# A change to a kernel

A Trainium2 kernel in Tile. Each change is traced through the code before it is run; then its result is given, and at the end why.

## The inputs

From the reference program:

~~~python
kernel_name = 'mk_hybrid_d1_jaxref_r4_5baa11'
~~~

The reference program's inputs, by name, type and shape:

~~~text
L0_attn_a_x: float32 [1, 4096, 256]
L0_attn_a_Wi: float32 [256, 256]
L0_attn_a_bi: float32 [256]
L0_attn_a_Wf: float32 [256, 256]
L0_attn_a_bf: float32 [256]
L0_attn_a_Wo: float32 [256, 256]
L0_attn_a_bo: float32 [256]
L0_attn_a_Ws: float32 [256, 256]
L0_attn_a_bs: float32 [256]
L0_attn_a_gamma: float32 [256]
L0_attn_a_beta: float32 [256]
L0_attn_b_Wq: float32 [256, 256]
L0_attn_b_bq: float32 [256]
L0_attn_b_Wk: float32 [256, 256]
L0_attn_b_bk: float32 [256]
L0_attn_b_Wv: float32 [256, 256]
L0_attn_b_bv: float32 [256]
L0_attn_b_Wo: float32 [256, 256]
L0_attn_b_bo: float32 [256]
L0_ffn_W_r: float32 [256, 256]
L0_ffn_W_k: float32 [256, 256]
L0_ffn_W_v: float32 [256, 256]
L0_ffn_mu_r: float32 [256]
L0_ffn_mu_k: float32 [256]
~~~

## The kernel

This version passes the check below.

~~~python
from contextlib import ExitStack
import numpy as np
import concourse.bass as bass
import concourse.tile as tile
from concourse import mybir
from concourse.masks import make_identity
from concourse._compat import with_exitstack
F32 = mybir.dt.float32
F32R = mybir.dt.float32r
BF16 = mybir.dt.bfloat16
AF = mybir.ActivationFunctionType
ALU = mybir.AluOpType
AX = mybir.AxisListType
PSUM = bass.MemoryType.PSUM
DRAM = bass.MemoryType.DRAM
P = 128
T = 4096
D = 256
NB = 8
QB = 512
HB = 256
HD = 16
NG = 4
EPS = 1e-5
NEG = -3e38
RINGS = 6, 6
SETS = 2, 3
LEAD = 160
RATE = 1.25
FIRST = [0], [1, 2, 3], [4, 5, 6]
LAG = 8
VW = 16 * (HD + 1) + 15
@with_exitstack
def hybrid_kernel(ctx: ExitStack, tc: tile.TileContext, x, w_s4, w_ffn, w_att, cvec, rvec, out):
    nc = tc.nc
    consts = ctx.enter_context(tc.tile_pool(name="consts", bufs=1))
    dram = ctx.enter_context(tc.tile_pool(name="dram", bufs=1, space=DRAM))
    small = ctx.enter_context(tc.tile_pool(name="small", bufs=2))
    att = ctx.enter_context(tc.tile_pool(name="att", bufs=1))
    psum = ctx.enter_context(tc.tile_pool(name="psum", bufs=1, space=PSUM))
    BI, BF, BO, BS, MUR, MUK, BQ, BK = range(8)
    GAM, BET, BV, BOA = range(4)
    WI, WF, WO, WS = range(4)
    WR, WK, WV = range(3)
    AQ, AK, AV, AO = range(4)
    nh = QB // HB * NB
    nj = HB // P
    kd = [dram.tile([8, 2, 48, QB], F32, name=f"kd{b}") for b in range(NB)]
    qd = [dram.tile([8, 2, 48, QB], F32, name=f"qd{b}") for b in range(NB)]
    vd = [dram.tile([P, 4, VW], F32, name=f"vd{b}") for b in range(NB)]
    x2d = [dram.tile([P, nj, D], F32, name=f"x2d{h}") for h in range(nh)]
    od = [dram.tile([P, 4, D], F32, name=f"od{b}") for b in range(NB)]
    turns = {"st": FIRST[0], "mx": FIRST[1], "o": [7], "dense": [5, 6, 0, 3, 1, 4, 2]}
    taken = dict.fromkeys(turns, 0)
    def bank(who, shape, name):
        i = turns[who][taken[who] % len(turns[who])]
        taken[who] += 1
        return psum.tile(shape, F32, tag=f"b{i}", name=name)
    def set_turns(who, banks):
        turns[who], taken[who] = banks, 0
    ident = consts.tile([P, P], F32, name="ident")
    make_identity(nc, ident)
    cv = consts.tile([P, 8, 2], F32, name="cv")
    nc.scalar.dma_start(cv, cvec)
    rv = consts.tile([P, 4, D], F32, name="rv")
    hb = consts.tile([P, 3, 2], F32, name="hb")
    nc.vector.tensor_scalar(hb, cv[:, 0:3, :], 0.5, None, ALU.mult)
    omu = consts.tile([P, 2, 2], F32, name="omu")
    nc.vector.tensor_scalar(omu, cv[:, MUR:MUK + 1, :], -1.0, 1.0, ALU.mult, ALU.add)
    mhalf = consts.tile([P, 4], F32, name="mhalf")
    nc.gpsimd.memset(mhalf, -0.5)
    carry = [consts.tile([P, 2, 1], F32, name=f"carry{i}") for i in range(2)]
    for t in carry:
        nc.gpsimd.memset(t, 0.0)
    ident_bf = consts.tile([P, P], BF16, name="ident_bf")
    nc.vector.tensor_copy(ident_bf, ident)
    mask_bf = consts.tile([P, P], BF16, name="mask_bf")
    nc.gpsimd.memset(mask_bf, 0.0)
    nc.gpsimd.affine_select(mask_bf, mask_bf, [[-1, P]], ALU.is_ge, NEG, base=0, channel_multiplier=1)
    class Dense:
        def __init__(self, work, bufs):
            self.work, self.bufs = work, bufs
        def tile(self, shape, tag, name, dtype=F32):
            return self.work.tile(shape, dtype, tag=tag, bufs=self.bufs.get(tag, 1), name=name)
        def parts(self, tag, n):
            return self.tile([P, 2, 2, HB], tag, f"{tag}_{n}", F32R)
        def split_weights(self, pool, src, name, eng):
            hi = pool.tile([P, 2, D], F32R, name=f"{name}_hi")
            lo = pool.tile([P, 2, D], F32R, name=f"{name}_lo")
            raw = self.tile([P, 2, D], "u", f"{name}_raw")
            eng.dma_start(raw, src)
            nc.scalar.copy(hi, raw)
            nc.gpsimd.tensor_tensor(lo, raw, hi.bitcast(F32), ALU.subtract)
            return hi, lo
        def normalise(self, dst, src, n):
            mv = small.tile([P, nj, 2], F32, tag=f"mv{n[0]}", name=f"mv_{n}")
            for j in range(nj):
                st = small.tile([P, 6], F32, tag=f"st{n[0]}", name=f"st_{n}_{j}")
                nc.vector.bn_stats(st, src[:, j])
                nc.vector.bn_aggr(mv[:, j], st)
            rs = small.tile([P, nj], F32, tag=f"rs{n[0]}", name=f"rs_{n}")
            nc.gpsimd.tensor_scalar(rs, mv[:, :, 1], EPS, None, ALU.add)
            nc.gpsimd.tensor_tensor(rs, rs, mhalf[:, 0:nj], ALU.pow)
            nm = small.tile([P, nj], F32, tag=f"nm{n[0]}", name=f"nm_{n}")
            nc.vector.scalar_tensor_tensor(nm, mv[:, :, 0], -1.0, rs, ALU.mult, ALU.mult)
            for j in range(nj):
                nc.scalar.activation(dst[:, j], src[:, j], AF.Identity, bias=nm[:, j:j + 1], scale=rs[:, j:j + 1])
        def turn(self, src, n):
            ps = bank("dense", [P, 2, HB], f"tp_{n}")
            for c in range(2):
                for j in range(nj):
                    nc.tensor.transpose(ps[:, c, j * P:(j + 1) * P], src[:, j, c * P:(c + 1) * P], ident)
            return ps
        def split(self, t, src, eng):
            nc.scalar.copy(t[:, 0], src)
            eng.tensor_tensor(t[:, 1], src, t[:, 0].bitcast(F32), ALU.subtract)
        def turn_split(self, src, tag, n):
            t = self.parts(tag, n)
            self.split(t, self.turn(src, n), nc.vector)
            return t
        def project(self, w, t, n):
            ps = bank("dense", [P, 2, HB], f"pj_{n}")
            terms = [(a, b, c) for c in range(2) for a, b in ((0, 0), (1, 0), (0, 1))]
            for e in range(2):
                for i, (a, b, c) in enumerate(terms):
                    nc.tensor.matmul(ps[:, e], w[a][:, c, e * P:(e + 1) * P], t[:, b, c], start=(i == 0), stop=(i == 5))
            return ps
        def project_tok(self, t, w, n):
            ps = bank("dense", [P, nj, D], f"pt_{n}")
            terms = [(a, b, c) for c in range(2) for a, b in ((0, 0), (1, 0), (0, 1))]
            for j in range(nj):
                for k, (a, b, c) in enumerate(terms):
                    nc.tensor.matmul(ps[:, j], t[:, b, c, j * P:(j + 1) * P], w[a][:, c], start=(k == 0), stop=(k == 5))
            return ps
        def ffn(self, dst, src, which, w, n):
            u = self.tile([P, nj, D], "u", f"fu_{n}")
            self.normalise(u, src, f"f{n}")
            ut = self.tile([P, 2, HB + 1], "fut", f"fut_{n}")
            nc.gpsimd.tensor_copy(ut[:, :, 0:1], carry[which])
            nc.scalar.copy(ut[:, :, 1:HB + 1], self.turn(u, f"f{n}"))
            yield
            nc.gpsimd.tensor_copy(carry[which], ut[:, :, HB:HB + 1])
            mixed = {}
            for m in (1, 0):
                mx = self.tile([P, 2, HB], "mx", f"mx{m}_{n}")
                for c in range(2):
                    nc.scalar.activation(mx[:, c], ut[:, c, 0:HB], AF.Copy, scale=omu[:, m, c:c + 1])
                    nc.vector.scalar_tensor_tensor(mx[:, c], ut[:, c, 1:HB + 1], cv[:, MUR + m, c:c + 1], mx[:, c],
                                                   ALU.mult, ALU.add)
                mixed[m] = self.parts(f"mix{m}", n)
                self.split(mixed[m], mx, nc.gpsimd)
            ps = self.project(w[WK], mixed[1], f"k{n}")
            k = self.tile([P, 2, HB], "k", f"k_{n}")
            nc.scalar.activation(k, ps, AF.Relu)
            nc.vector.tensor_tensor(k, k, k, ALU.mult)
            ka = self.parts("ka", n)
            self.split(ka, k, nc.vector)
            yield
            ps = self.project_tok(mixed[0], w[WR], f"r{n}")
            r = self.tile([P, nj, D], "r", f"r_{n}")
            nc.scalar.activation(r, ps, AF.Tanh, scale=0.5)
            yield
            ps = self.project_tok(ka, w[WV], f"v{n}")
            nc.vector.scalar_tensor_tensor(r, r, 1.0, ps, ALU.add, ALU.mult)
            nc.vector.scalar_tensor_tensor(dst, r, 0.5, src, ALU.mult, ALU.add)
            yield
    def alternate(streams):
        streams = list(streams)
        while streams:
            for s in list(streams):
                try:
                    next(s)
                    yield
                except StopIteration:
                    streams.remove(s)
    ring, sets = [], []
    def add_tiles(pool, nring, nsets):
        for _ in range(nsets):
            i = add_tiles.sets
            add_tiles.sets += 1
            qs = [pool.tile([P, QB], F32R, name=f"q{i}{h}") for h in range(4)]
            for t in qs:
                nc.gpsimd.memset(t.bitcast(F32), 0.0)
            sets.append(qs)
        for _ in range(nring):
            i = add_tiles.ring
            add_tiles.ring += 1
            kt = pool.tile([P, 2, QB], F32R, name=f"kr{i}")
            nc.gpsimd.memset(kt.bitcast(F32), 0.0)
            nc.gpsimd.memset(kt[0:2].bitcast(F32), 1.0)
            nc.gpsimd.memset(kt[64:66].bitcast(F32), 1.0)
            ring.append((kt, pool.tile([P, 4, 83], F32, name=f"vr{i}")))
    add_tiles.sets = add_tiles.ring = 0
    mst = [att.tile([P, 4, 32], F32, name=f"mst{i}") for i in range(2)]
    units = [(g, b) for g in range(NG) for b in range(NB)]
    kv, qset = {}, {}
    pieces = {"n": 0}
    ready = {}
    state = {"lead": 0, "loaded": 0, "max": -1, "main": -1, "credit": 0.0, "fill": 0.0, "ahead": False}
    last_pe = [None]
    later = []
    def in_turn(ins):
        if last_pe[0] is not None:
            tc.add_manual_dep(ins.ins, last_pe[0].ins.name, mybir.DependencyInfo(
                mybir.DependencyClass.NoSync, mybir.DependencyReason.DATA), reason="in_turn")
        last_pe[0] = ins
    def load_ahead():
        while state["loaded"] < len(units):
            g, b = units[state["loaded"]]
            if b not in ready or not ring or not sets:
                return
            kt, v = kv[g, b] = ring.pop(0)
            for half in range(2):
                nc.sync.dma_start(kt[64 * half + 2:64 * half + 50].bitcast(F32),
                                  kd[b][2 * g:2 * g + 2, half].rearrange("a r t -> r a t"))
            qs = qset[g, b] = sets.pop(0)
            for h in range(4):
                r0 = 64 * (h % 2)
                nc.gpsimd.memset(qs[h][r0:r0 + 2].bitcast(F32), 0.0)
                nc.sync.dma_start(qs[h][r0 + 2:r0 + 50].bitcast(F32), qd[b][2 * g + h // 2, h % 2])
            nc.sync.dma_start(v, vd[b][:, :, 68 * g:68 * g + 83])
            state["loaded"] += 1
    def unit_max(g, b):
        n = f"{g}{b}"
        qs = qset[g, b]
        mp = small.tile([P, 16, 8], F32, tag="mp", name=f"mp{n}")
        for h in range(4):
            for j in range(4):
                q = qs[h][:, j * P:(j + 1) * P]
                for c in range(b + 1):
                    ps = bank("mx", [P, QB], f"mx{n}_{h}_{j}_{c}")
                    keys = kv[g, c][0][:, h // 2]
                    w = QB
                    if c < b:
                        in_turn(nc.tensor.matmul(ps, q, keys, start=True, stop=True))
                    else:
                        w = (j + 1) * P
                        w2 = max(w, 256)
                        in_turn(nc.tensor.matmul(ps[:, 0:w2], q, keys[:, 0:w2], start=True, stop=False))
                        in_turn(nc.tensor.matmul(ps[:, w - P:w], ident_bf, mask_bf, start=False, stop=True))
                    nc.vector.tensor_reduce(mp[:, 4 * j + h, c:c + 1], ps[:, 0:w], AX.X, ALU.max)
                    yield
        m = small.tile([P, 4, 4], F32, tag="m", name=f"m{n}")
        nc.vector.tensor_reduce(m.rearrange("p a b -> p (a b)"), mp[:, :, 0:b + 1], AX.X, ALU.max)
        ms = mst[units.index((g, b)) % 2]
        hi = small.tile([P, 4, 4], F32R, tag="mhi", name=f"mhi{n}")
        nc.vector.tensor_scalar(hi, m, -1.0, None, ALU.mult)
        nc.vector.tensor_copy(ms[:, :, 0:8:2], hi.bitcast(F32))
        nc.vector.scalar_tensor_tensor(ms[:, :, 1:8:2], m, -1.0, hi.bitcast(F32), ALU.mult, ALU.subtract)
        def finish():
            pt = bank("mx", [P, QB], f"mt{n}")
            for j in range(4):
                in_turn(nc.tensor.transpose(pt[0:32, j * P:(j + 1) * P], ms[:, j], ident))
            mr = small.tile([8, QB], F32R, tag="mr", bufs=1, name=f"mr{n}")
            nc.scalar.copy(mr, pt[0:8])
            for h in range(4):
                r0 = 64 * (h % 2)
                nc.sync.dma_start(qs[h][r0:r0 + 2].bitcast(F32), mr[2 * h:2 * h + 2].bitcast(F32))
        later.append([6, (g, b), finish])
    def all_max():
        for i, (g, b) in enumerate(units):
            while state["loaded"] <= i or (not state["ahead"] and pieces["n"] < ready[b] + LAG):
                yield False
            for _ in unit_max(g, b):
                yield True
            state["max"] = i
    stream = all_max()
    def search(n):
        for _ in range(n):
            more = next(stream, False)
            state["lead"] += more
            if not more:
                return False
        return True
    def pass_time(upto=None):
        for item in list(later):
            item[0] -= 1
            if item[0] <= 0 or item[1] == upto:
                later.remove(item)
                item[2]()
    fillers = []
    front_pools, back_pools = ExitStack(), ExitStack()
    late = {}
    def widen():
        if not late:
            front_pools.close()
            late["more"] = back_pools.enter_context(tc.tile_pool(name="more", bufs=1, reuse_waits="tile"))
            late["back"] = back_pools.enter_context(tc.tile_pool(name="back", bufs=1, reuse_waits="tile"))
            add_tiles(late["more"], RINGS[1], SETS[1])
            state["ahead"] = True
            set_turns("mx", [3, 4, 5, 6])
            set_turns("st", [0, 1, 2])
            load_ahead()
    def fill(n):
        for _ in range(n):
            while fillers:
                try:
                    if next(fillers[0]) is not False:
                        pieces["n"] += 1
                    break
                except StopIteration:
                    fillers.pop(0)
            if not fillers:
                widen()
                return
            load_ahead()
    def unit_main(i, search_rate, fill_rate):
        g, b = units[i]
        n = f"{g}{b}"
        qs = qset[g, b]
        o = bank("o", [P, QB], f"o{n}")
        nk = 4 * b + 4
        pend = None
        def values(i, kb, kj, q0, p):
            for h in range(4):
                in_turn(nc.tensor.matmul(o[32 * h:32 * h + 32, q0:], kv[g, kb][1][:, kj, 17 * h:17 * h + 32],
                                         p[:, h, q0:], start=(i == 0), stop=(i == nk - 1), tile_position=(0, 32 * h)))
        order = list(range(4 * b, nk)) + list(range(4 * b))
        for i, kt in enumerate(order):
            kb, kj = divmod(kt, 4)
            q0 = kj * P if kb == b else 0
            s0 = min(q0, 256)
            p = att.tile([P, 4, QB], F32, tag="p", bufs=3, name=f"p{n}_{kt}")
            for h in range(4):
                st = bank("st", [P, QB], f"s{n}_{kt}_{h}")
                in_turn(nc.tensor.matmul(st[:, s0:], kv[g, kb][0][:, h // 2, kj * P:(kj + 1) * P], qs[h][:, s0:],
                                         start=True, stop=True))
                state["lead"] -= 1
                state["credit"] += search_rate(4 * i + h)
                k = int(state["credit"])
                state["credit"] -= k
                search(k)
                state["fill"] += fill_rate(4 * i + h)
                k = int(state["fill"])
                state["fill"] -= k
                fill(k)
                pass_time()
                nc.scalar.activation(p[:, h, q0:], st[:, q0:], AF.Exp, scale=0.25)
            if kb == b:
                nc.gpsimd.affine_select(p[:, :, q0:q0 + P], p[:, :, q0:q0 + P], [[0, 4], [1, P]], ALU.is_ge, 0.0,
                                        base=0, channel_multiplier=-1)
            if pend is not None:
                values(*pend)
            pend = (i, kb, kj, q0, p)
        values(*pend)
        ot = att.tile([P, QB], F32, tag="ot", name=f"ot{n}")
        nc.scalar.copy(ot, o)
        def finish():
            pt = bank("mx", [P, 4, P], f"ott{n}")
            for j in range(4):
                in_turn(nc.tensor.transpose(pt[:, j], ot[:, j * P:(j + 1) * P], ident))
            ptv = pt.rearrange("p j (h w) -> p j h w", w=32)
            rc = small.tile([P, 4, 4], F32, tag="rc", name=f"rc{n}")
            nc.vector.reciprocal(rc, ptv[:, :, :, 16])
            oa = att.tile([P, 4, 64], F32, tag="oa", bufs=2, name=f"oa{n}")
            nc.vector.tensor_tensor(oa.rearrange("p j (h w) -> p j h w", w=16), ptv[:, :, :, 0:16],
                                    rc.unsqueeze(3).to_broadcast([P, 4, 4, 16]), ALU.mult)
            nc.sync.dma_start(od[b][:, :, 64 * g:64 * g + 64], oa)
            done.add((g, b))
        later.append([6, ("o", g, b), finish])
        sets.append(qset.pop((g, b)))
        if b == NB - 1:
            ring.extend(kv.pop((g, c)) for c in range(NB))
        load_ahead()
    done = set()
    fr = front_pools.enter_context(tc.tile_pool(name="front", bufs=1, reuse_waits="tile"))
    de = Dense(fr, {"x": 4, "hl": 2, "u": 2, "su": 3, "ut": 2, "y": 2, "x1": 2, "x2": 2, "fut": 2})
    ws4, wffn, watt = {}, {}, {}
    xs = {}
    def load_x(h):
        if h < nh:
            xs[h] = de.tile([P, nj, D], "x", f"x_{h}")
            nc.sync.dma_start(xs[h], x[h * HB:(h + 1) * HB].rearrange("(j p) d -> p j d", p=P))
    load_x(0)
    for i, nm, eng in ((WS, "ws", nc.sync), (WI, "wi", nc.scalar), (WF, "wf", nc.sync), (WO, "wo", nc.scalar)):
        ws4[i] = de.split_weights(fr, w_s4[:, i], nm, eng)
    nc.scalar.dma_start(rv, rvec.partition_broadcast(P))
    for h in (1, 2):
        load_x(h)
    for i, nm in ((WK, "wk"), (WR, "wr"), (WV, "wv")):
        wffn[i] = de.split_weights(consts, w_ffn[:, i], nm, nc.sync)
    for i, nm in ((AQ, "aq"), (AK, "ak"), (AV, "av")):
        watt[i] = de.split_weights(fr, w_att[:, i], nm, nc.sync)
    vstage = fr.tile([P, nj, VW], F32, name="vstage")
    nc.gpsimd.memset(vstage, 1.0)
    hlast = [None]
    x1s, x2s = {}, {}
    us, uts, ys = {}, {}, {}
    def enter(h):
        u = us[h] = de.tile([P, nj, D], "su", f"u_{h}")
        de.normalise(u, xs[h], f"a{h}")
        nc.gpsimd.tensor_tensor(xs[h], xs[h], rv[:, BET:BET + 1].to_broadcast([P, nj, D]), ALU.add)
        uts[h] = de.turn_split(u, "ut", f"a{h}")
        load_x(h + 3)
        yield
    def recur(h):
        ut = uts.pop(h)
        g = {}
        for i in (WS, WI, WF, WO):
            ps = de.project(ws4[i], ut, f"g{h}_{i}")
            g[i] = de.tile([P, 2, HB], "y" if i == WO else f"g{i}", f"g{i}_{h}")
            for e in range(2):
                if i == WS:
                    nc.scalar.activation(g[i][:, e], ps[:, e], AF.Tanh, bias=cv[:, BS, e:e + 1])
                else:
                    nc.scalar.activation(g[i][:, e], ps[:, e], AF.Tanh, bias=hb[:, i, e:e + 1], scale=0.5)
            if i == WI:
                nc.vector.scalar_tensor_tensor(g[WS], g[WI], 1.0, g[WS], ALU.add, ALU.mult)
            if i == WF:
                nc.gpsimd.tensor_scalar(g[WF], g[WF], 0.5, 0.5, ALU.mult, ALU.add)
                hs = de.tile([P, 2, HB], "h", f"h{h}")
                for e in range(2):
                    nc.vector.tensor_tensor_scan(hs[:, e], g[WF][:, e], g[WS][:, e],
                                                 0.0 if h == 0 else hlast[0][:, e], ALU.mult, ALU.add)
                hlast[0] = small.tile([P, 2, 1], F32, tag="hl", name=f"hl{h}")
                nc.gpsimd.tensor_copy(hlast[0], hs[:, :, HB - 1:HB])
            if i == WO:
                ys[h] = g[WO]
                nc.vector.scalar_tensor_tensor(ys[h], g[WO], 1.0, hs, ALU.add, ALU.mult)
            yield
    def leave(h):
        xt, u, y = xs.pop(h), us.pop(h), ys.pop(h)
        ps = bank("dense", [P, nj, D], f"zp_{h}")
        for j in range(nj):
            for c in range(2):
                nc.tensor.transpose(ps[:, j, c * P:(c + 1) * P], y[:, c, j * P:(j + 1) * P], ident)
        nc.vector.scalar_tensor_tensor(u, ps, 0.25, u, ALU.mult, ALU.add)
        de.normalise(u, u, f"z{h}")
        nc.gpsimd.tensor_tensor(u, u, rv[:, GAM:GAM + 1].to_broadcast([P, nj, D]), ALU.mult)
        x1s[h] = de.tile([P, nj, D], "x1", f"x1_{h}")
        nc.gpsimd.tensor_tensor(x1s[h], u, xt, ALU.add)
        yield
    def first_ffn(h):
        x2s[h] = de.tile([P, nj, D], "x2", f"x2_{h}")
        yield from de.ffn(x2s[h], x1s.pop(h), 0, wffn, f"1{h}")
        nc.sync.dma_start(x2d[h], x2s[h])
    def qkv(h):
        b, t0 = h // 2, HB * (h % 2)
        u = de.tile([P, nj, D], "u", f"u3_{h}")
        de.normalise(u, x2s.pop(h), f"c{h}")
        ut = de.turn_split(u, "u3t", f"c{h}")
        yield
        for w, bias, dst, isk in ((AK, BK, kd[b], True), (AQ, BQ, qd[b], False)):
            ps = de.project(watt[w], ut, f"qk{h}_{w}")
            for e in range(2):
                hl = de.tile([P, 2, HB], "hl", f"hl{h}_{e}_{w}", F32R)
                hi, lo = hl[:, 0], hl[:, 1]
                nc.scalar.activation(hi, ps[:, e], AF.Identity, bias=cv[:, bias, e:e + 1])
                nc.vector.scalar_tensor_tensor(lo, ps[:, e], cv[:, bias, e:e + 1], hi.bitcast(F32), ALU.add, ALU.subtract)
                for k, t in enumerate((hi, lo, hi) if isk else (hi, hi, lo)):
                    nc.sync.dma_start(
                        dst[4 * e:4 * e + 4, :, 16 * k:16 * k + 16, t0:t0 + HB].rearrange("a h r t -> (a h) r t"),
                        t.bitcast(F32))
            yield
        ps = de.project_tok(ut, watt[AV], f"v{h}")
        nc.vector.tensor_tensor(
            vstage[:, :, 0:272].rearrange("p j (h w) -> p j h w", w=17)[:, :, :, 0:16],
            ps.rearrange("p j (h w) -> p j h w", w=16),
            rv[:, BV].rearrange("p (h w) -> p h w", w=16).unsqueeze(1).to_broadcast([P, nj, 16, 16]), ALU.add)
        nc.sync.dma_start(vd[b][:, nj * (h % 2):nj * (h % 2) + nj], vstage)
        if h % 2:
            ready[b] = pieces["n"]
        yield
    def front():
        stages = (enter, recur, leave, first_ffn, qkv)
        for k in range(nh + len(stages) - 1):
            yield from alternate(stage(k - i) for i, stage in reversed(list(enumerate(stages))) if 0 <= k - i < nh)
    fillers.append(front())
    fill(20)
    for t in mst:
        nc.gpsimd.memset(t, 0.0)
    add_tiles(att, RINGS[0], SETS[0])
    while 0 not in ready:
        fill(1)
    fill(LAG)
    set_turns("dense", FIRST[2])
    def back(bk):
        wo = bk.split_weights(late["back"], w_att[:, AO], "ao", nc.sync)
        x3s = {}
        def project_out(h):
            b, j0 = h // 2, nj * (h % 2)
            oa = bk.tile([P, nj, D], "oa", f"boa{h}")
            nc.sync.dma_start(oa, od[b][:, j0:j0 + nj])
            x3 = x3s[h] = bk.tile([P, nj, D], "x", f"x3{h}")
            nc.sync.dma_start(x3, x2d[h])
            oat = bk.turn_split(oa, "oat", f"o{h}")
            nc.gpsimd.tensor_tensor(x3, x3, rv[:, BOA:BOA + 1].to_broadcast([P, nj, D]), ALU.add)
            yield
            ps = bk.project_tok(oat, wo, f"ao{h}")
            nc.vector.tensor_tensor(x3, ps, x3, ALU.add)
            yield
        def second_ffn(h):
            x3 = x3s.pop(h)
            yield from bk.ffn(x3, x3, 1, wffn, f"2{h}")
            nc.sync.dma_start(out[h * HB:(h + 1) * HB].rearrange("(j p) d -> p j d", p=P), x3)
        for h in range(nh):
            streams = [second_ffn(h - 1)] if h else []
            if (NG - 1, h // 2) in done:
                streams.append(project_out(h))
                yield from alternate(streams)
            else:
                yield from alternate(streams)
                while (NG - 1, h // 2) not in done:
                    yield False
                yield from project_out(h)
        yield from second_ffn(nh - 1)
    for i, (g, b) in enumerate(units):
        while state["max"] < i:
            if not search(1):
                fill(1)
            pass_time()
        pass_time((g, b))
        ns = 16 * (b + 1)
        if fillers and g == 0:
            goal = min(28 * (b + 3) + 14 * 4, 14 * nh + 8) - pieces["n"]
            rate = max(goal, 0) / ns
            left = 16 * (b + 2) / ns
            unit_main(i, lambda k: left, lambda k: rate)
        elif g == NG - 1:
            if b == 0:
                bk = Dense(late["back"], {"x": 2})
                set_turns("mx", [3, 4, 5])
                set_turns("dense", [6])
                fillers.append(back(bk))
            rate = 12 * 1.2 / ns
            unit_main(i, lambda k: RATE if state["lead"] < LEAD else 1.0, lambda k: rate)
        else:
            unit_main(i, lambda k: RATE if state["lead"] < LEAD else 1.0, lambda k: 0.0)
        state["main"] = i
    for item in list(later):
        item[2]()
    set_turns("dense", [6, 0, 1, 2, 3, 4, 5])
    while fillers:
        fill(1)
    back_pools.close()
def kernel(**inputs):
    import concourse.bacc as bacc
    from concourse.bass_utils import run_bass_kernel_spmd
    a = {k: np.asarray(v) for k, v in inputs.items()}
    def mat(w):
        return w.reshape(2, P, D).transpose(1, 0, 2)
    arrays = {
        "x": a["L0_attn_a_x"].reshape(T, D),
        "w_s4": np.stack([mat(a["L0_attn_a_" + n]) for n in ("Wi", "Wf", "Wo", "Ws")], 1),
        "w_ffn": np.stack([mat(a["L0_ffn_" + n].T) for n in ("W_r", "W_k", "W_v")], 1),
        "w_att": np.stack([mat(a["L0_attn_b_" + n].T) for n in ("Wq", "Wk", "Wv", "Wo")], 1),
        "cvec": np.stack([a[n].reshape(2, P).T for n in (
            "L0_attn_a_bi", "L0_attn_a_bf", "L0_attn_a_bo", "L0_attn_a_bs", "L0_ffn_mu_r", "L0_ffn_mu_k",
            "L0_attn_b_bq", "L0_attn_b_bk")], 1),
        "rvec": np.stack([a[n] for n in ("L0_attn_a_gamma", "L0_attn_a_beta", "L0_attn_b_bv", "L0_attn_b_bo")], 0),
    }
    nc = bacc.Bacc("TRN2", target_bir_lowering=False, num_devices=1)
    feed, args = {}, []
    for n, v in arrays.items():
        v = np.ascontiguousarray(v)
        feed[f"in_{n}_dram"] = v
        args.append(nc.dram_tensor(f"in_{n}_dram", v.shape, mybir.dt.from_np(v.dtype), kind="ExternalInput").ap())
    args.append(nc.dram_tensor("out_0_dram", (T, D), F32, kind="ExternalOutput").ap())
    with tile.TileContext(nc) as tc:
        hybrid_kernel(tc, *args)
    r = run_bass_kernel_spmd(nc, [feed], core_ids=[0])
    return r.results[0]["out_0_dram"].reshape(1, T, D)
~~~

## The check

Each version is built for the chip and then run in the instruction-level simulator with its race detector on. The run must end, and the outputs must be finite and agree with the reference within bounds. A version can fail by a data race, a semaphore race, a deadlock, NaN or inf, wrong values, a read of memory that it has not written, or a refusal by the build. The simulator fills memory that was never written with NaN and refuses most reads of bytes that still belong to an earlier tile. Tile gives a tile its slot at its first write; tiles of one tag take their slots in the order in which the code first writes them, while other ready work may be reordered; a deadlock over slots is found when the kernel is built.

## Change 1, to the kernel above

~~~diff
--- before.py
+++ after.py
@@ -164,15 +164,17 @@
             nc.vector.scalar_tensor_tensor(r, r, 1.0, ps, ALU.add, ALU.mult)
             nc.vector.scalar_tensor_tensor(dst, r, 0.5, src, ALU.mult, ALU.add)
             yield
-    def alternate(streams):
-        streams = list(streams)
-        while streams:
-            for s in list(streams):
-                try:
-                    next(s)
+    def in_periods(order, n):
+        running = {}
+        for k in range(n + max(d for _, d in order)):
+            for stage, d in order:
+                h = k - d
+                if 0 <= h < n:
+                    if (stage, h) not in running:
+                        running[stage, h] = stage(h)
+                    while next(running[stage, h], None) is False:
+                        yield False
                     yield
-                except StopIteration:
-                    streams.remove(s)
     ring, sets = [], []
     def add_tiles(pool, nring, nsets):
         for _ in range(nsets):
@@ -461,11 +463,9 @@
         if h % 2:
             ready[b] = pieces["n"]
         yield
-    def front():
-        stages = (enter, recur, leave, first_ffn, qkv)
-        for k in range(nh + len(stages) - 1):
-            yield from alternate(stage(k - i) for i, stage in reversed(list(enumerate(stages))) if 0 <= k - i < nh)
-    fillers.append(front())
+    E, R, L, F, Q = enter, recur, leave, first_ffn, qkv
+    fillers.append(in_periods([(R, 1), (F, 3), (Q, 4), (R, 1), (F, 3), (Q, 4), (R, 1), (E, 0), (Q, 4), (R, 1),
+                               (F, 2), (Q, 4), (L, 1), (F, 2)], nh))
     fill(20)
     for t in mst:
         nc.gpsimd.memset(t, 0.0)
@@ -479,6 +479,8 @@
         x3s = {}
         def project_out(h):
             b, j0 = h // 2, nj * (h % 2)
+            while (NG - 1, b) not in done:
+                yield False
             oa = bk.tile([P, nj, D], "oa", f"boa{h}")
             nc.sync.dma_start(oa, od[b][:, j0:j0 + nj])
             x3 = x3s[h] = bk.tile([P, nj, D], "x", f"x3{h}")
@@ -493,17 +495,8 @@
             x3 = x3s.pop(h)
             yield from bk.ffn(x3, x3, 1, wffn, f"2{h}")
             nc.sync.dma_start(out[h * HB:(h + 1) * HB].rearrange("(j p) d -> p j d", p=P), x3)
-        for h in range(nh):
-            streams = [second_ffn(h - 1)] if h else []
-            if (NG - 1, h // 2) in done:
-                streams.append(project_out(h))
-                yield from alternate(streams)
-            else:
-                yield from alternate(streams)
-                while (NG - 1, h // 2) not in done:
-                    yield False
-                yield from project_out(h)
-        yield from second_ffn(nh - 1)
+        O, F = project_out, second_ffn
+        return in_periods([(F, 1), (O, 0), (F, 1), (O, 0), (F, 1), (F, 0)], nh)
     for i, (g, b) in enumerate(units):
         while state["max"] < i:
             if not search(1):
~~~

### Trace

1. Inventory of the hunks.
   - Hunk 1 drops `alternate` and adds `in_periods(order, n)`, which steps each generator once per `(stage, d)` entry.
   - Hunk 2 replaces `front()` by a 14-entry list over enter, recur, leave, first_ffn and qkv. It affects the emission order for tags x, su, ut, y, x1, x2, fut, mix*, ka, r, hl and u3t, the "dense" banks, `pieces["n"]`, and the DRAM tiles kd, qd, vd, x2d.
   - Hunk 3 puts the wait `while (NG - 1, b) not in done: yield False` inside `project_out`.
   - Hunk 4 turns `back` into a plain function that returns `in_periods([(F, 1), (O, 0), (F, 1), (O, 0), (F, 1), (F, 0)], nh)`. It touches od, x2d, out and the back pool.

2. Stepping rule. For an entry the code runs `while next(running[stage, h], None) is False: yield False` and then `yield`. A bare `yield` returns None, and `None is False` is false, so each entry resumes its generator exactly once, apart from the False waits. A generator is therefore resumed as many times as its stage has entries. Nothing runs it to StopIteration afterwards. The old `alternate` did, through `except StopIteration: streams.remove(s)`.

3. Yields against entries, front.
   - enter: one yield, one entry `(E, 0)`.
   - recur: four passes of the loop over (WS, WI, WF, WO), four yields, four `(R, 1)` entries.
   - leave: one and one.
   - qkv: yields after `turn_split`, after the K pass, after the Q pass and after V, so four, with four `(Q, 4)` entries. `ready[b]` is set before the last yield, so it is reached.
   - first_ffn: `de.ffn` yields after the `ut` copy, after `self.split(ka, ...)`, after the Tanh for `r`, and after the write of `dst`, so four. The entries are two `(F, 2)` and two `(F, 3)`, so four.
   
   Total 14 per h, which agrees with `14 * nh + 8`.

4. Question: is any code left after the last yield that was reached? In enter, recur, leave and qkv nothing follows it. In first_ffn, `yield from de.ffn(...)` is followed by `nc.sync.dma_start(x2d[h], x2s[h])`. For h=0: k=2 gives resumes 1 and 2, k=3 gives resumes 3 and 4. Resume 4 emits the `dst` write and stops at ffn's final `yield`. The DMA needs a fifth resume. At k=4 and later, no F entry has h=0, since d is 2 or 3. The middle trip h=8 gets k=10 and 11 only. The last, h=15, gets k=17 and 18; the loop runs to k=19 and has no F entry for it then. The store into `x2d[h]` is emitted for no h. Discarding a suspended generator does not execute its remaining statements.

5. Question: does anything else write x2d? The only other mention is `nc.sync.dma_start(x3, x2d[h])` in `project_out`, a read. qkv takes its data from the SBUF tile `x2s.pop(h)`, so the attention part is unaffected. The residual source for the back half is DRAM that no instruction has written.

6. Back list. project_out: two bare yields, two `(O, 0)` entries, and its last instruction comes before its second yield, so it completes. second_ffn: `(F, 0)` once and `(F, 1)` three times make four resumes; ffn has four yields. The store `nc.sync.dma_start(out[h * HB:(h + 1) * HB]...)` follows them and again needs a fifth. No row of `out` is ever written, for any h from 0 to 15.

7. Gate on attention. `project_out` now yields False until the unit is done; `in_periods` passes that on with `yield False`, and `fill` does not count it. The final drain calls every `item[2]()` in `later` before `while fillers`, so `done` is complete. No endless Python loop arises. The od read follows the od stores in code order.

8. Front slots.
   - x (4 bufs): at k, `load_x(k+3)` is issued at E with x of k-1 still needed by L of the same k, five tiles named for four slots. L's add depends on R's products and existing tiles, not on that load, so it can free the slot.
   - su (3): spans E(h) at k=h to L(h) at h+1.
   - ut (2): written at E(h), last used by the fourth R at k=h+1, so two are live.
   - x1 (2): written at L, k=h+1, last read by F's fourth resume at k=h+3; the tile of h+2 is written later in that same k.
   - mix0 and ka (1): written on resume 2, used on resumes 3 and 4 of the next k, ahead of the next resume 2.
   - x2 (2): written on resume 4 at k=h+3, read at the first Q of k=h+4.
   - u3t (1): made at the first Q and last read at the fourth.
   
   No cycle shows.

9. Order of carried state. `carry[which]` is rewritten on resume 2 of h at k=h+2 (last entry) and read on resume 1 of h+1 at k=h+3. `hlast` is updated by the third R and read by the third R of h+1. Both sequences hold.

10. Progress of `fill`. `ready[7]` lands close to 224 pieces, so `ready[b] + LAG` may not be met by count. Exhausting the filler calls `widen`, which sets `state["ahead"] = True`, and the search proceeds. The build gets to the back part. There `back(bk)` now emits the `ao` weight loads at the append, after `late["back"]` exists, since `Dense(late["back"], ...)` was made from it a line earlier.

11. Weighing. Two certain faults have one cause, the missing fifth resume: the store to x2d and the store to out. The x2d one is met first, because `project_out(0)` loads `x2d[0]` into x3 while the kernel is running, whereas the empty `out` would only be seen at the end as NaN. A build-time complaint about a tile that is read and never written is possible, but it is the same fault. The forecast is a read of memory that was never written.

Verdict before the run: it reads memory that it has not written, or goes out of bounds (chance of passing: 2 in 100).

### Result

The version produced NaN or inf.

~~~text
NonfiniteError: x2d0_93 has 65536 nan elements, 100%
~~~

## Trying a fix

Step 4 found this fault. The message's `x2d0_93` is `x2d[0]`, and 65536 is 128 × 2 × 256, the whole tile. Step 6 has the same slip for `out`. A repair can emit each store on the fourth resume; moving ffn's last yield behind both stores keeps 14 pieces.

~~~diff
--- before.py
+++ after.py
@@ -164,5 +164,4 @@
             nc.vector.scalar_tensor_tensor(r, r, 1.0, ps, ALU.add, ALU.mult)
             nc.vector.scalar_tensor_tensor(dst, r, 0.5, src, ALU.mult, ALU.add)
-            yield
     def in_periods(order, n):
         running = {}
@@ -437,4 +436,5 @@
         yield from de.ffn(x2s[h], x1s.pop(h), 0, wffn, f"1{h}")
         nc.sync.dma_start(x2d[h], x2s[h])
+        yield
     def qkv(h):
         b, t0 = h // 2, HB * (h % 2)
@@ -496,4 +496,5 @@
             yield from bk.ffn(x3, x3, 1, wffn, f"2{h}")
             nc.sync.dma_start(out[h * HB:(h + 1) * HB].rearrange("(j p) d -> p j d", p=P), x3)
+            yield
         O, F = project_out, second_ffn
         return in_periods([(F, 1), (O, 0), (F, 1), (O, 0), (F, 1), (F, 0)], nh)
~~~

Resume 4 of each ffn stage now runs past the `dst` write, emits its store and stops at the moved yield, so `x2d` and `out` are written for every h. Yield counts and piece counts stay the same. The store into `x2d[h]` precedes the `x2s.pop(h)` of qkv, and each store precedes the next writer of its slot. The remaining risk is a second fault hidden in the new order, such as a slot wait or a wrong value. Chance of passing: 91 in 100.

The patched version passed the check.

The pass confirms that `x2d` and `out` get written and that the check meets no further fault in the patched version; the patched version was not run on a chip. It cures the fault: both stores now come on the fourth resume, with no wait or dependency beyond those that the two stores bring with them. It gives up no part of the change and no overlap that it set up. The `x2d` and `out` hunks were not run apart, so neither is proven alone.

## Why change 1 failed

The rule that decides the case is that `in_periods` resumes a generator once per list entry, False waits aside, so code behind the last `yield` that the entries reach is never emitted. It comes from the code; the NaN fill comes from the check's description. Before the change the trailing `yield` was harmless, because `alternate` kept calling `next` until `StopIteration`.

A chip would be harmed too. The code emits neither store, so x3 would take whatever lies in that DRAM and `out` would never be written.

The trace in hindsight. The cause was right, but the outcome was named differently: step 11 forecasts "a read of memory that was never written", while the reported result is NaN. It is the same event, since unwritten memory is filled with NaN.

Steps 3, 4 and 5 decided it and hold when recounted. A slip in step 10 changes nothing: `Dense(late["back"], {"x": 2})` stands three lines above the append, not "a line earlier".

Step 6's second fault, the missing store to `out`, is real by the code, though the failing run did not show it; the patched version mends both. Step 11's doubt about a build complaint is settled: the failing run reported NaN data. The pass also agrees with step 8, which saw no cycle over slots in the new order.

To carry over. When generators that used to be driven to StopIteration are instead resumed a fixed number of times, count yields against entries for each one, inner `yield from` included. Then look for instructions after the last yield reached, since they are never emitted.
